# A change to a kernel

A Trainium2 kernel in Tile. Each change is traced through the code before it is run; then its result is given, and at the end why.

## The inputs

From the reference program:

~~~python
kernel_name = 'mk_prb_d2_jaxref_r8_4517a7'
~~~

The reference program's inputs, by name, type and shape:

~~~text
L0_attn_h: float32 [16, 256, 128]
L0_attn_Wqvk: float32 [128, 384]
L0_attn_Wo: float32 [128, 128]
L0_ffn_router_w: float32 [8, 128]
L0_ffn_router_b: float32 [8]
L0_ffn_W: float32 [8, 128, 256]
L0_ffn_V: float32 [8, 128, 256]
L0_ffn_W_out: float32 [8, 256, 128]
L1_attn_Wq: float32 [8, 16, 16]
L1_attn_Wk: float32 [8, 16, 16]
L1_attn_Wv: float32 [8, 16, 16]
L1_attn_W1: float32 [128, 128]
L1_attn_W2: float32 [128, 128]
L1_attn_gn_w: float32 [128]
L1_attn_gn_b: float32 [128]
L1_ffn_Wr: float32 [128, 8]
L1_ffn_br: float32 [8]
L1_ffn_W1: float32 [8, 128, 512]
L1_ffn_b1: float32 [8, 512]
L1_ffn_W2: float32 [8, 512, 128]
L1_ffn_b2: float32 [8, 128]
~~~

## The kernel

This version passes the check below. Parts that the changes do not touch are left out, as marked.

~~~python
import math
from contextlib import ExitStack
from functools import partial
import numpy as np
import concourse.bass as bass
import concourse.tile as tile
from concourse import mybir
from concourse.masks import make_identity
from concourse._compat import with_exitstack
F32 = mybir.dt.float32
BF16 = mybir.dt.bfloat16
I32 = mybir.dt.int32
# ... lines 13 to 17 left out
P = 128
# ... lines 19 to 21 left out
E = 8
CAP = 256
NCH = CAP // 128
DH = 256
H1 = 8
FF = 512
NFC = FF // P
FEW = 512
NFEW = FEW // P
# ... lines 31 to 57 left out
):
    nc = tc.nc
    B, S, D = h.shape
    N = B * S
    NT = N // P
    NBLK = NT // 4
    assert S == 2 * P and D == P
    x_dram = h.rearrange("b s d -> (b s) d").rearrange("(t p) d -> p t d", p=P)
    o_dram = out.rearrange("b s d -> (b s) d").rearrange("(t p) d -> p t d", p=P)
    const = ctx.enter_context(tc.tile_pool(name="const", bufs=1))
    xpool = ctx.enter_context(tc.tile_pool(name="xpool", bufs=1))
    w1pool = ctx.enter_context(tc.tile_pool(name="w1pool", bufs=1))
    dram = ctx.enter_context(tc.tile_pool(name="dram", bufs=1, space=DRAM))
    def bc(ap, shape):
        return ap.to_broadcast(list(shape))
# ... lines 73 to 78 left out
    ident = const.tile([P, P], F32)
# ... lines 80 to 84 left out
    before = const.tile([P, P], F32)
# ... lines 86 to 106 left out
    slots = const.tile([P, FEW], F32)
    nc.gpsimd.iota(slots, pattern=[[1, FEW]], base=0, channel_multiplier=0, allow_small_or_imprecise_dtypes=True)
# ... lines 109 to 119 left out
    carry = const.tile([P, E, NT], F32)
    nc.vector.memset(carry, 1.0)
    nc.vector.memset(carry[:, :, 0:1], 0.0)
    WR = D + E
    xtab = dram.tile([N + FEW, WR], F32)
    ytab = dram.tile([N + CAP, D], F32)
    acc = dram.tile([N + FEW, D], F32)
    big = ctx.enter_context(tc.tile_pool(name="big", bufs=1))
    wk = ctx.enter_context(tc.tile_pool(name="wk", bufs=2))
    ps = ctx.enter_context(tc.tile_pool(name="ps", bufs=8, space=PSUM))
    def bank(shape, name="sc"):
        return ps.tile(shape, F32, tag="sc", name=name)
    chain = {"on": False}
    class InOrder:
        def __init__(self, engine):
            self.engine = engine
            self.last = None
        def __getattr__(self, name):
            f = getattr(self.engine, name)
            def issue(*args, **kw):
                ins = f(*args, **kw)
                if chain["on"] and self.last is not None:
                    tc.add_manual_dep(
                        ins.ins,
                        self.last.name,
# ... lines 145 to 147 left out
                self.last = ins.ins if chain["on"] else None
                return ins
            return issue
    pe, dve, act, pool, sp = (InOrder(e) for e in (nc.tensor, nc.vector, nc.scalar, nc.gpsimd, nc.sync))
    def matmul(*args, **kw):
        return pe.matmul(*args, **kw)
    def transpose(*args):
        return pe.transpose(*args)
    def tt(o, a, b, op, eng=None):
        (eng or dve).tensor_tensor(o, a, b, op)
    xnw = big.tile([P, NT, WR], F32, tag="xnw")
    xnT = big.tile([P, N], F32)
    def ln_stats(mv, t, k):
        st = wk.tile([P, 6], F32, tag="lnst", bufs=4, name="st")
        dve.bn_stats(st, x[:, t, :])
        dve.bn_aggr(mv[:, k, :], st)
    def rsqrt_of(o, var):
# ... lines 165 to 168 left out
        pool.tensor_scalar(o.bitcast(I32), v.bitcast(I32), -0.5, 1597463007.0, ALU.mult, ALU.add)
        for _ in range(3):
            tt(z, o, o, ALU.mult, pool)
            tt(z, z, v, ALU.mult, pool)
            pool.tensor_scalar(z, z, -0.5, 1.5, ALU.mult, ALU.add)
            tt(o, o, z, ALU.mult, pool)
    def normalize(o, t, mv, rstd, k):
        dve.tensor_scalar(o, x[:, t, :], mv[:, k, 0:1], rstd[:, k : k + 1], ALU.subtract, ALU.mult)
    mv0 = big.tile([P, NT, 2], F32)
    rstd0 = big.tile([P, NT], F32)
    def transpose0(i):
        pT = bank([P, 4, P], "pT")
        for k in range(4):
            transpose(pT[:, k, :], xnw[:, 4 * i + k, 0:D], ident)
        act.copy(xnT[:, 512 * i : 512 * i + 512], pT.rearrange("p k n -> p (k n)"))
    def inverse0(i):
        ts = slice(4 * i, 4 * i + 4)
        rsqrt_of(rstd0[:, ts], mv0[:, ts, 1])
    def normalize0(i, ks):
        for t in range(4 * i + ks[0], 4 * i + ks[-1] + 1):
            normalize(xnw[:, t, 0:D], t, mv0, rstd0, t)
# ... lines 190 to 192 left out
    dve.tensor_reduce(r32, ident.rearrange("p (j r) -> p r j", j=4), AX.X, ALU.add)
# ... lines 194 to 196 left out
    dve.tensor_scalar(qm, km, 1.0 / math.sqrt(D), None, ALU.mult)
    kone = r32[:, 16:17]
    spread = w1pool.tile([H0, H0, 8], F32)
    dve.tensor_copy(spread, bc(ident[0:H0, 0:H0].unsqueeze(2), [H0, H0, 8]))
# ... lines 201 to 207 left out
    for n, c0 in ((0, 0), (1, 2 * D)):
# ... lines 209 to 212 left out
            )
    wo_sb = w1pool.tile([P, D], F32)
    for s in range(2):
        for a in range(2):
            for j in range(4):
                r, hd = 64 * s + 32 * a + 8 * j, 8 * (8 * s + 2 * j + a)
                sp.dma_start(wo_sb[r : r + 8, :], Wo[hd : hd + 8, :])
    rw_sb = w1pool.tile([E, D], F32)
    sp.dma_start(rw_sb, router_w)
    rb_sb = w1pool.tile([P, E], F32)
    sp.dma_start(rb_sb, router_b.partition_broadcast(P))
    zeros = big.tile([P, NFEW, WR], F32)
    pool.memset(zeros, 0.0)
    sp.dma_start(xtab[N : N + FEW, :].rearrange("(p r) d -> p r d", p=P), zeros)
    WV_sb = big.tile([P, 2, E, DH], F32, tag="WV")
    Wout_sb = big.tile([P, E, DH // P, D], F32)
    def zero(table, q):
        part = table[q * N // 8 : (q + 1) * N // 8, :].rearrange("(p r) d -> p r d", p=P)
        sp.dma_start(part, zeros[:, :, 0:D])
    def loads0():
        for e in range(0, E, 4):
            es = slice(e, e + 4)
            for k, src in ((0, W), (1, V)):
                for c in range(2):
                    e2 = slice(e + 2 * c, e + 2 * c + 2)
                    sp.dma_start(WV_sb[:, k, e2], src[e2].rearrange("e d f -> d e f"))
                    yield
            for c in range(2):
                e2 = slice(e + 2 * c, e + 2 * c + 2)
                sp.dma_start(Wout_sb[:, e2], W_out[e2].rearrange("e (c p) d -> p e c d", p=P))
                yield
# ... lines 244 to 247 left out
    for i, wsrc in enumerate((Wq, Wk, Wv)):
        sp.dma_start(wst[:, i, :], wsrc.rearrange("h d e -> (h d) e"))
    rW1_sb = w1pool.tile([P, D], F32)
    sp.dma_start(rW1_sb, rW1)
    rW2_sb = w1pool.tile([P, D], F32)
    sp.dma_start(rW2_sb, rW2)
    gnw_sb = w1pool.tile([P, 1], F32)
    sp.dma_start(gnw_sb, gn_w.unsqueeze(1))
    gnb_sb = w1pool.tile([P, 1], F32)
    sp.dma_start(gnb_sb, gn_b.unsqueeze(1))
    wr_sb = w1pool.tile([P, E], F32)
    sp.dma_start(wr_sb, Wr)
    br_sb = w1pool.tile([P, E], F32)
    sp.dma_start(br_sb, br.partition_broadcast(P))
    b1_sb = w1pool.tile([E * NFC, P], F32)
    sp.dma_start(b1_sb, fb1.rearrange("e (c p) -> (e c) p", p=P))
    b2_sb = w1pool.tile([E, D], F32)
    sp.dma_start(b2_sb, fb2)
# ... lines 266 to 268 left out
    def project(n):
        cols = slice(S * n, S * n + S)
        kU = wk.tile([P, 2, S], F32, tag="kU", name="kU")
        qM = wk.tile([P, 2, 2, S], F32, tag="qM", name="qM")
        pq = bank([P, 2, S], "pq")
        pk = bank([P, 2, S], "pk")
        for m, o in ((0, pq), (1, pk)):
            for s in range(2):
                matmul(o[:, s, :], lhsT=wqk[:, m, s, :], rhs=xnT[:, cols], start=True, stop=True)
        for a in range(2):
            act.activation(qM[:, :, a, :], pq, AF.Copy, scale=qm[:, a : a + 1])
        dve.tensor_scalar(kU, pk, kone, None, ALU.add)
        return kU, qM, vas[n % 3]
    def project_v(n):
        pv = bank([P, 2, P], "pv")
        for t in range(2):
            matmul(
                pv[:, t, :],
                lhsT=xnT[:, S * n + t * P : S * n + t * P + P],
                rhs=wqvk_sb[:, D : 2 * D],
# ... lines 289 to 293 left out
    def top(ops, u, js, nm):
        kU, qM, _ = ops
        banks = {j: bank([P, 512], "top") for j in js}
        todo = {j: [] for j in js}
        for j in js:
            r = slice(32 * j, 32 * j + 32)
            if u == 0:
                matmul(banks[j], lhsT=ident_bf, rhs=cmask.rearrange("p j k -> p (j k)"), start=True, stop=True)
                out = banks[j].rearrange("p (s a k) -> p s a k", s=2, a=2)
                for s in range(2):
                    for a in range(2):
                        todo[j].append((out[:, s, a], qM[r, s, a, 0:P], kU[r, s, 0:P], False, P))
            else:
# ... lines 307 to 309 left out
                for a in range(2):
                    todo[j].append((out[:, a], qM[r, s, a, P:S], kU[r, s, :], False, S))
        def after():
            for j in js:
                if u == 0:
                    o = nm[:, 0].rearrange("p (h j) -> p h j", j=4)[:, :, j]
                    i = banks[j].rearrange("p (a k) -> p a k", k=P)
                else:
                    o = nm[:, 1].rearrange("p (h j) -> p h j", j=4)[:, 2 * u - 2 : 2 * u, j]
                    i = banks[j].rearrange("p (a k) -> p a k", a=2)
                dve.tensor_reduce(o, i, AX.X, ALU.max, negate=True)
        return todo, after
    def top_rows(ops, nm):
        qM = ops[1]
        pm = bank([16, S], "pm")
        for c in range(2):
            transpose(pm[:, c * P : c * P + P], nm[:, c, :], ident)
        mT = wk.tile([16, S], F32, tag="mT", name="mT")
        dve.tensor_copy(mT, pm)
        for s in range(2):
            for a in range(2):
                h0 = 8 * s + 4 * a
                sp.dma_start(qM[16:P:32, s, a, :], mT[h0 : h0 + 4, :])
    def weights(ops, u, js, pts):
        kU, qM, _ = ops
        if u not in pts:
            pts[u] = wk.tile([P, 4, 512], F32, tag="pt1" if u == 0 else "pt0", bufs=1 if u == 0 else 2, name="pt")
        pt = pts[u]
        banks = {j: bank([P, 512], "wts") for j in js}
        todo = {j: [] for j in js}
# ... lines 340 to 348 left out
        def after():
            for j in js:
                act.activation(pt[:, j, :], banks[j], AF.Exp)
            diag = pt[:, js[0] : js[0] + 2, :]
            if u == 0:
                diag, m = diag.rearrange("p j (a q) -> p (j a) q", q=P), 8
            else:
                diag, m = diag.rearrange("p j (a q) -> p (j a) q", q=S)[:, :, 0:P], 4
            return pool.affine_select(
                out=diag,
                in_=diag,
                compare_op=ALU.is_ge,
                fill=0.0,
                base=0,
                pattern=[[0, m], [1, P]],
                channel_multiplier=-1,
            )
        return todo, after
    def together(*parts):
        todo = {}
        for t, _ in parts:
# ... lines 370 to 377 left out
    def values(ops, s, pts, num, dd):
# ... lines 379 to 396 left out
        sv = wk.tile([P, 2, S], F32, tag="sv", name="sv")
        act.copy(sv, av)
        sp.dma_start(dd[8 * s : 8 * s + 8, :].rearrange("(a j) q -> j a q", a=2), sv[2:P:32, :, :])
        for a in range(2):
            r = slice(64 * s + 32 * a, 64 * s + 32 * a + 32)
            sp.dma_start(num[r, :], sv[a:P:4, a, :])
    def denominators(dd):
        dc = wk.tile([P, 32], F32, tag="dc", name="dc")
        sp.dma_start(dc, dd.rearrange("r (c q) -> (r c) q", q=32))
        yield
        yield
        dr = wk.tile([P, 32], F32, tag="dr", name="dr")
        dve.reciprocal(dr, dc)
        di = dram.tile([H0, S], F32, tag="di", bufs=3, name="di")
        sp.dma_start(di.rearrange("r (c q) -> (r c) q", q=32), dr)
        yield
        yield
        den = wk.tile([H0, S], F32, tag="den", name="den")
        sp.dma_start(den, di)
        held["den"] = den
        yield
    def divide(num, den):
        pd = bank([P, S], "pd")
        matmul(pd, lhsT=spread.rearrange("r g d -> r (g d)"), rhs=den, start=True, stop=True)
        wv = wk.tile([P, S], F32, tag="wv", name="wv")
        tt(wv, num, pd, ALU.mult)
        return wv
    def project_out(n, wv):
        po = bank([P, 2, P], "po")
        for c in range(2):
            matmul(po[:, c, :], lhsT=wv[:, c * P : c * P + P], rhs=wo_sb, start=True, stop=True)
        t = 2 * n
        tt(x[:, t : t + 2, :], po, x[:, t : t + 2, :], ALU.add)
    idx = big.tile([P, E, NCH], I32)
    idx1 = big.tile([P, E, NFEW], I32)
    def pairwise(v, tie, nt, tags):
        vj = bc(v.unsqueeze(2), [P, nt, E, E])
        vi = bc(v.unsqueeze(3), [P, nt, E, E])
# ... lines 435 to 437 left out
        tt(g, vj, vi, ALU.is_gt)
        tt(q4, vj, vi, ALU.is_equal)
        tt(q, q, bc(tie.rearrange("p i j -> p (i j)").unsqueeze(1), [P, nt, E * E]), ALU.mult)
# ... lines 441 to 443 left out
    dve.tensor_scalar(rev, eid, -1.0, float(E), ALU.mult, ALU.add)
    lg = wk.tile([P, NT, E], F32, tag="xn1", bufs=1, name="lg")
    rwT = w1pool.tile([P, E], F32)
    def logits(i):
        plog = bank([P, 4, E], "plog")
        for k in range(4):
            t = 4 * i + k
            matmul(plog[:, k, :], lhsT=xnT[:, t * P : t * P + P], rhs=rwT, start=True, stop=True)
        tt(lg[:, 4 * i : 4 * i + 4, :], plog, bc(rb_sb.unsqueeze(1), [P, 4, E]), ALU.add)
    def load_router():
        prw = bank([P, 512], "prw")
        transpose(prw[:, 0:E], rw_sb, ident[0:E, 0:E])
        dve.tensor_copy(rwT, prw[:, 0:E])
    def choose():
        ra = wk.tile([P, 4, NT, E], F32, tag="qTm", name="ra")
        pick = ra[:, 0:2]
        eq, rest = ra[:, 2], ra[:, 3]
        val = wk.tile([P, 2, NT], F32, tag="rt", bufs=3, name="val")
        src = lg
        for k in range(2):
            dve.tensor_reduce(val[:, k, :], src, AX.X, ALU.max)
            tt(eq, src, bc(val[:, k, :].unsqueeze(2), [P, NT, E]), ALU.is_equal)
            tt(eq, eq, bc(rev.unsqueeze(1), [P, NT, E]), ALU.mult)
            yield
            at_ = wk.tile([P, NT], F32, tag="rt", bufs=3, name="at_")
            dve.tensor_reduce(at_, eq, AX.X, ALU.max)
            tt(pick[:, k], eq, bc(at_.unsqueeze(2), [P, NT, E]), ALU.is_equal)
            if k == 0:
                dve.scalar_tensor_tensor(rest, pick[:, 0], -3.0e38, lg, ALU.mult, ALU.add)
                src = rest
            yield
        asg = wk.tile([P, E, NT], F32, tag="qs", name="asg")
        tt(asg.rearrange("p e t -> p t e"), pick[:, 0], pick[:, 1], ALU.add)
        ed = wk.tile([P, NT], F32, tag="rt", bufs=3, name="ed")
        tt(ed, val[:, 1, :], val[:, 0, :], ALU.subtract)
        act.activation(ed, ed, AF.Exp)
        yield
        w0 = wk.tile([P, NT], F32, tag="rt", bufs=3, name="w0")
        dve.tensor_scalar(w0, ed, 1.0, None, ALU.add)
        dve.reciprocal(w0, w0)
        tt(ed, ed, w0, ALU.mult)
        for k, w in ((0, w0), (1, ed)):
            tt(pick[:, k], pick[:, k], bc(w.unsqueeze(2), [P, NT, E]), ALU.mult)
        yield
        tt(xnw[:, :, D : D + E], pick[:, 0], pick[:, 1], ALU.add)
        table = xtab[0:N, :].rearrange("(t p) d -> p t d", p=P)
        find = search(asg, NCH)
        for q in range(8):
            ts = slice(4 * q, 4 * q + 4)
# ... lines 493 to 499 stand in the diff
        matmul(pcnt[:, 1, :], lhsT=ones, rhs=asg_f, start=True, stop=True)
        tot = wk.tile([P, E * NT], F32, tag="qs", name="tot")
        dve.tensor_copy(tot, pcnt[:, 1, :])
        come = wk.tile([P, E * NT], F32, tag="sq", name="come")
        tt(come, pcnt[:, 0, :], asg_f, ALU.add)
        run = wk.tile([P, E, NT], F32, tag="s", name="run")
        run_f = run.rearrange("p e t -> p (e t)")
        dve.tensor_tensor_scan(run_f, carry.rearrange("p e t -> p (e t)"), tot, 0.0, ALU.mult, ALU.add)
        yield
        tt(tot, run_f, tot, ALU.subtract, pool)
        tt(come, come, tot, ALU.add, pool)
        slot_no = bc(slotc[:, 0:nch].unsqueeze(1), [P, E, nch])
        void = wk.tile([P, E, nch], F32, tag="void", bufs=1, name="void")
        tt(void, slot_no, bc(run[:, :, NT - 1 : NT], [P, E, nch]), ALU.is_ge)
        row = wk.tile([P, nch], F32, tag="row", bufs=1, name="row")
        dve.tensor_scalar(row, slotc[:, 0:nch], float(N - (P - 1)), None, ALU.add)
        tt(void, void, bc(row.unsqueeze(1), [P, E, nch]), ALU.mult)
        held["run"] = run
        yield
        yield
        pcT = bank([P, 512], "pcT")
        for h in range(2):
            transpose(pcT[:, h * P : h * P + P], come[:, h * P : h * P + P], ident)
            matmul(
                pcT[:, 2 * P + h : 2 * P + h + 1],
                lhsT=tot[0:1, h * P : h * P + P],
                rhs=ones[0:1, 0:1],
                start=True,
                stop=True,
                skip_group_check=True,
            )
        by = wk.tile([P, 2, P], F32, tag="sq", name="by")
        dve.tensor_copy(by, pcT[:, 0 : 2 * P].rearrange("p (h k) -> p h k", h=2))
        lim = wk.tile([P, 4], F32, tag="lim", bufs=1, name="lim")
        dve.tensor_copy(lim[:, 0:2], pcT[:, 2 * P : 2 * P + 2])
        tag, slot = "kT" if nch == NCH else "qTm", slots[:, 0 : nch * P]
        within = wk.tile([P, 2, nch * P], F32, tag=tag, name="within")
# ... lines 537 to 545 stand in the diff
        held["search"] = within, by, void
        yield
        yield
    def search_expert(e, nch=NCH, idx=idx):
        within, by, void = held["search"]
        pw = bank([P, nch, P], "pw")
        r = slice(32 * (e % 4), 32 * (e % 4) + 32)
        for c in range(nch):
            matmul(
                pw[:, c, :],
                lhsT=within[r, e // 4, c * P : c * P + P],
                rhs=by[r, e // 4, :],
                start=True,
                stop=True,
            )
        leq = wk.tile([P, nch, P - 1], BF16, tag="gp" if nch > NCH else "pw_g", bufs=1 if nch > NCH else 2, name="leq")
        tt(leq, pw[:, :, 0 : P - 1], bc(slotc[:, 0:nch].unsqueeze(2), [P, nch, P - 1]), ALU.is_le)
        o = wk.tile([P, nch], F32, tag="slot", name="slot")
        dve.tensor_reduce(o, leq, AX.X, ALU.add)
        tt(o, o, pw[:, :, P - 1], ALU.add)
        tt(o, o, void[:, e, :], ALU.add, pool)
# ... lines 567 to 572 stand in the diff
        xk = held["xk"][:, e % 3]
        for c in range(NCH):
            pool.indirect_dma_start(
                out=xk[:, c, :],
                out_offset=None,
                in_=xtab,
                in_offset=bass.IndirectOffsetOnAxis(ap=idx[:, e, c : c + 1], axis=0),
            )
        held[e] = [xk]
    def expert_a(e):
        xk = held[e][0]
        pxs = bank([P, CAP], "pxs")
        for c in range(NCH):
            transpose(pxs[:, c * P : c * P + P], xk[:, c, 0:D], ident)
        xsT = wk.tile([P, CAP], F32, tag="sq", name="xsT")
        act.copy(xsT, pxs)
        held[e] = [xk, xsT]
    def expert_b(e):
        xsT = held[e].pop()
        pb = bank([P, 2, CAP], "pb")
        pa = bank([P, 2, CAP], "pa")
# ... lines 594 to 597 left out
        act.activation(sb, pb, AF.Tanh, scale=0.5)
        hT = wk.tile([P, 2, CAP], F32, tag="s", name="ehT")
        dve.scalar_tensor_tensor(sb, sb, 1.0, pb, ALU.add, ALU.mult)
        dve.scalar_tensor_tensor(hT, sb, 0.5, pa, ALU.mult, ALU.mult)
        held[e].append(hT)
    def expert_c(e):
        xk, hT = held.pop(e)
        py = bank([P, 2, D], "py")
        for c in range(2):
            for f in range(2):
                matmul(
                    py[:, c, :],
                    lhsT=hT[:, f, c * P : c * P + P],
                    rhs=Wout_sb[:, e, f, :],
# ... lines 612 to 614 left out
        ys = wk.tile([P, 2, D], F32, tag="rg", name="ys")
        for c in range(2):
            act.activation(ys[:, c, :], py[:, c, :], AF.Copy, scale=xk[:, c, D + e : D + e + 1])
        held[e] = ys
    def scatter(e, c):
        pool.indirect_dma_start(
            out=ytab,
            out_offset=bass.IndirectOffsetOnAxis(ap=idx[:, e, c : c + 1], axis=0),
            in_=held[e][:, c, :],
            in_offset=None,
            compute_op=ALU.add,
        )
    def experts():
        steps = [search_expert, gather, None, expert_a, expert_b, expert_c]
        steps += [partial(scatter, c=c) for c in range(NCH)]
        for portion in range(2 * E + len(steps) - 2):
            for k in reversed(range(len(steps))):
                e, odd = divmod(portion - k, 2)
# ... lines 633 to 635 left out
    def combine(i):
        pool.dma_start(
            out=x[:, 4 * i : 4 * i + 4, :],
            in_=ytab[512 * i : 512 * i + 512, :].rearrange("(t p) d -> p t d", p=P),
            accum_op=ALU.add,
        )
        yield
    lin = np.linspace(np.log(1.0 / 512.0), np.log(1.0 / 32.0), H1)
# ... lines 644 to 647 left out
    kdec = w1pool.tile([P, H1], F32)
    wqk1 = w1pool.tile([P, 2, H1, 16], F32)
    wtok = w1pool.tile([P, 2 * D + E], F32)
    avg = w1pool.tile([P, H1], F32)
    b1T = w1pool.tile([P, E * NFC], F32)
    vms = [w1pool.tile([P, 2, 4, 4, 16], F32, name=f"vm{k}") for k in range(3)]
    prob = big.tile([P, NT, E], F32)
    gate = big.tile([P, NT, E], F32)
    retd = [dram.tile([P, 512], F32, name=f"retd{i}") for i in range(NBLK)]
    gstd = [dram.tile([H1, 512], F32, name=f"gstd{i}") for i in range(NBLK)]
    def prepare1():
        lrow = w1pool.tile([P, H1], F32)
        for hd in range(H1):
            pool.memset(lrow[:, hd : hd + 1], lng[hd])
# ... lines 662 to 666 left out
        act.activation(kdec, lrow, AF.Exp, scale=back)
        lmine = w1pool.tile([P, H1], F32)
        tt(lmine, lrow, blk16, ALU.mult)
        lcol = w1pool.tile([P, 2], F32)
        dve.tensor_reduce(lcol[:, 0:1], lmine, AX.X, ALU.add)
        dve.tensor_scalar(lcol[:, 1:2], lcol[:, 0:1], -1.0, None, ALU.mult)
        yield
        act.activation(qpow, ahead, AF.Exp, scale=lcol[:, 0:1])
        act.activation(kpow, ahead, AF.Exp, scale=lcol[:, 1:2])
        vmean = w1pool.tile([P, 1], F32)
        dve.tensor_reduce(vmean, wst[:, 2, :], AX.X, ALU.add)
        dve.tensor_scalar(vmean, vmean, 1.0 / 16.0, None, ALU.mult)
# ... lines 679 to 704 left out
    def transpose1(i, xn1):
        pT = bank([P, 4, P], "pT")
# ... lines 707 to 709 left out
    def retention_in(i):
        cols = slice(512 * i, 512 * i + 512)
        pq = bank([P, 512], "pq1")
        matmul(pq, lhsT=wqk1[:, 0].rearrange("p h e -> p (h e)"), rhs=xnT[:, cols], start=True, stop=True)
        qTm = wk.tile([P, 2, 512], F32, tag="qTm", name="qTm")
# ... lines 715 to 721 left out
    def scores1(n, ops1, s, gs):
        qTm, kT = ops1
# ... lines 724 to 732 left out
        pool.affine_select(
# ... lines 734 to 736 left out
            fill=0.0,
# ... lines 738 to 768 left out
    def retained(n, ops1, s, tok, rg):
        qTm, _ = ops1
        vm, st = tok
        pret = bank([P, S], "pret")
        for t in range(2):
            for a in range(2):
                for j in range(4):
                    matmul(
# ... lines 777 to 781 left out
                        skip_group_check=True,
                    )
        c = slice((n % 2) * S + P, (n % 2) * S + S)
        for a in range(2):
            matmul(
                pret[:, P:S],
                lhsT=st.rearrange("p h d -> p (h d)"),
                rhs=qTm[:, a, c],
                start=False,
                stop=True,
                skip_group_check=True,
            )
        half = rg[:, (n % 2) * S : (n % 2) * S + S]
        tt(
            half.rearrange("p (c n) -> p c n", c=2),
            pret.rearrange("p (c n) -> p c n", c=2),
            bc(qpow.unsqueeze(1), [P, 2, P]),
            ALU.mult,
# ... lines 800 to 803 left out
    def variance(n, sq, pvar):
        matmul(pvar[:, (n % 2) * S : (n % 2) * S + S], lhsT=avg, rhs=sq, start=True, stop=True)
    def group_std(i, rg, pvar):
        sp.dma_start(retd[i], rg)
        v8 = wk.tile([H1, 512], F32, tag="v8", bufs=1, name="v8")
        act.copy(v8, pvar)
        dv = dram.tile([H1, 512], F32, tag="dv", bufs=2, name="dv")
        sp.dma_start(dv, v8)
        yield
        yield
        vc = wk.tile([P, 32], F32, tag="vc", name="vc")
        sp.dma_start(vc, dv.rearrange("r (c q) -> (r c) q", q=32))
        yield
        yield
        vr = wk.tile([P, 32], F32, tag="vr", name="vr")
        rsqrt_of(vr, vc)
        sp.dma_start(gstd[i].rearrange("r (c q) -> (r c) q", q=32), vr)
        yield
    def gates(i):
        p = prob[:, 4 * i : 4 * i + 4, :]
        red = wk.tile([P, 4], F32, tag="red", name="red")
        dve.tensor_reduce(red, p, AX.X, ALU.max)
        tt(p, p, bc(red.unsqueeze(2), [P, 4, E]), ALU.subtract)
        act.activation(p, p, AF.Exp)
        yield
        dve.tensor_reduce(red, p, AX.X, ALU.add)
        dve.reciprocal(red, red)
        tt(p, p, bc(red.unsqueeze(2), [P, 4, E]), ALU.mult)
        g = pairwise(p, lower_eq, 4, ("pw_g", "pw_q"))
        yield
        cnt = wk.tile([P, 4, E], F32, tag="cnt", name="cnt")
        gp = wk.tile([P, 4, E, E], F32, tag="gp", bufs=1, name="gp")
        tt(gp, g, bc(p.unsqueeze(2), [P, 4, E, E]), ALU.mult, pool)
        dve.tensor_reduce(cnt, g, AX.X, ALU.add)
        dve.tensor_scalar(cnt, cnt, 1.5, None, ALU.is_lt)
        yield
        cum = wk.tile([P, 4, E], F32, tag="cum", name="cum")
        dve.tensor_reduce(cum, gp, AX.X, ALU.add)
        dve.tensor_scalar(cum, cum, TOP_P, None, ALU.is_lt)
        tt(cum, cum, cnt, ALU.max)
        tt(gate[:, 4 * i : 4 * i + 4, :], p, cum, ALU.mult)
        rows = xtab[512 * i : 512 * i + 512, :].rearrange("(t p) d -> p t d", p=P)
        sp.dma_start(rows[:, :, D:WR], gate[:, 4 * i : 4 * i + 4, :])
        yield
    def layer1(i):
# ... lines 849 to 857 left out
        xn1 = wk.tile([P, 4, D], F32, tag="xn1", bufs=1, name="xn1")
# ... lines 859 to 861 left out
        rows = xtab[512 * i : 512 * i + 512, :].rearrange("(t p) d -> p t d", p=P)
        sp.dma_start(rows[:, :, 0:D], xn1)
# ... lines 864 to 867 left out
        rg = wk.tile([P, 512], F32, tag="rg", name="rg")
# ... lines 869 to 877 left out
        tok1 = tokens(2 * i + 1)
        scores1(2 * i + 1, ops1, s1, (0, 1))
        yield
        tok1 = state(tok1)
        scores1(2 * i + 1, ops1, s1, (2, 3))
        yield
        sq0 = retained(2 * i, ops1, s0, tok0, rg)
        yield
        pvar = bank([H1, 512], "pvar")
        sq1 = retained(2 * i + 1, ops1, s1, tok1, rg)
        yield
# ... lines 889 to 895 stand in the diff
        done.add(i)
    def norms0():
        for i in range(2, NBLK + 4):
            for half in range(2):
                if i < NBLK:
                    for t in (4 * i + 2 * half, 4 * i + 2 * half + 1):
                        ln_stats(mv0, t, t)
                    if half == 1:
                        inverse0(i)
                if 2 <= i - 2 < NBLK:
                    normalize0(i - 2, (2 * half, 2 * half + 1))
                if half == 0 and 2 <= i - 3 < NBLK:
                    transpose0(i - 3)
                if half == 1 and 2 <= i - 3 < NBLK:
# ... lines 910 to 915 left out
    def load1():
        for q in range(E):
            sp.dma_start(fW1_sb[:, q, :], fW1[q])
            yield
            sp.dma_start(fW2_sb[:, q, :, :], fW2[q].rearrange("(c p) d -> p c d", p=P))
            yield
            zero(acc, q)
            yield
    NF = 8
    def after(portion, *gens):
        return [portion, [g for g in gens]]
    beside = [after(0, loads0()), after(0, norms0(), choose(), experts()), after(22, prepare1())]
    starts = [max(58 + 10 * i, (2 * i + 2) * NF + 3) for i in range(NBLK)]
    beside += [after(starts[i], combine(i)) for i in range(NBLK)]
    beside += [after(starts[i] + 4, layer1(i)) for i in range(NBLK - 1)]
    at = {"portion": 0}
    def fill():
        for start, gens in beside:
            while gens and start <= at["portion"]:
                try:
                    next(gens[0])
                    break
# ... lines 938 to 943 stand in the diff
        ops[n] = project(n)
        project_v(n)
    maxima[0] = wk.tile([P, 2, 16], F32, tag="nm", name="nm")
    for u in range(3):
        together(top(ops[0], u, (0, 1), maxima[0]), top(ops[0], u, (2, 3), maxima[0]))
    top_rows(ops[0], maxima[0])
    chain["on"] = True
    prev = None
    fW1_sb = fW2_sb = None
    for n in range(B):
        pts = {}
        num = wk.tile([P, S], F32, tag="num", name="num")
        dd = dram.tile([H0, S], F32, tag="dd", bufs=3, name="dd")
        if n + 1 < B:
            maxima[n + 1] = wk.tile([P, 2, 16], F32, tag="nm", name="nm")
        sums = denominators(prev[1]) if prev is not None else iter(())
        for u in range(3):
            for js, others in (((0, 1), (2, 3)), ((2, 3), (0, 1))):
                parts = [weights(ops[n], u, others, pts)]
                if n + 1 < B:
                    parts.insert(0, top(ops[n + 1], u, js, maxima[n + 1]))
                together(*parts)
# ... lines 966 to 972 stand in the diff
            top_rows(ops[n + 1], maxima[n + 1])
        if n + 2 < B:
            project_v(n + 2)
        values(ops[n], 0, pts, num, dd)
        if prev is not None:
            wv = divide(prev[0], held["den"])
        values(ops[n], 1, pts, num, dd)
        fill()
        if prev is not None:
            project_out(n - 1, wv)
        prev = num, dd
        fill()
        if n == 8:
# ... lines 986 to 1128 stand in the diff
                for i in range(NBLK):
                    add_gathered(i)
            for i in range(NBLK):
                dense(i, e)
# ... lines 1133 to 1145 stand in the diff
    "L0_attn_Wo",
    "L0_ffn_router_w",
    "L0_ffn_router_b",
    "L0_ffn_W",
    "L0_ffn_V",
    "L0_ffn_W_out",
    "L1_attn_Wq",
    "L1_attn_Wk",
    "L1_attn_Wv",
    "L1_attn_W1",
    "L1_attn_W2",
    "L1_attn_gn_w",
# ... lines 1158 to 1166 left out
def kernel(**inputs):
    import concourse.bacc as _bacc
    from concourse.bass_utils import run_bass_kernel_spmd as _run
    nc = _bacc.Bacc("TRN2", target_bir_lowering=False, num_devices=1)
    arrays, args = {}, []
    for name in _INS:
        a = np.ascontiguousarray(inputs[name])
        arrays[f"in_{name}_dram"] = a
        args.append(
            nc.dram_tensor(f"in_{name}_dram", a.shape, mybir.dt.from_np(a.dtype), kind="ExternalInput").ap()
        )
    for i, (shape, dtype) in enumerate(_OUTS):
        dt = mybir.dt.from_np(np.dtype(dtype))
        args.append(nc.dram_tensor(f"out_{i}_dram", shape, dt, kind="ExternalOutput").ap())
# ... lines 1181 to 1185 left out
~~~

## The check

Each version is built for the chip and then run in the instruction-level simulator with its race detector on. The run must end, and the outputs must be finite and agree with the reference within bounds. A version can fail by a data race, a semaphore race, a deadlock, NaN or inf, wrong values, a read of memory that it has not written, or a refusal by the build. The simulator fills memory that was never written with NaN and refuses most reads of bytes that still belong to an earlier tile. Tile gives a tile its slot at its first write; tiles of one tag take their slots in the order in which the code first writes them, while other ready work may be reordered; a deadlock over slots is found when the kernel is built.

## Change 1, to the kernel above

~~~diff
--- before.py
+++ after.py
@@ -493,7 +493,7 @@
             sp.dma_start(table[:, ts, :], xnw[:, ts, :])
             next(find, None)
             yield
-    def search(asg, nch):
+    def search(asg, nch, both=False):
         pcnt = bank([P, 2, E * NT], "pcnt")
         asg_f = asg.rearrange("p e t -> p (e t)")
         matmul(pcnt[:, 0, :], lhsT=before, rhs=asg_f, start=True, stop=True)
@@ -537,9 +537,10 @@
         pool.tensor_copy(lim[:, 2:4], by[:, :, P - 1])
         past = wk.tile([P, 2, nch * P], F32, tag=tag, name="past")
         for h in range(2):
-            pool.tensor_scalar(within[:, h, :], slot, lim[:, h : h + 1], None, ALU.is_ge)
-            pool.tensor_scalar(past[:, h, :], slot, lim[:, 2 + h : 3 + h], None, ALU.is_ge)
-        tt(within, within, past, ALU.subtract, pool)
+            eng = dve if both and h == 0 else pool
+            eng.tensor_scalar(within[:, h, :], slot, lim[:, h : h + 1], None, ALU.is_ge)
+            eng.tensor_scalar(past[:, h, :], slot, lim[:, 2 + h : 3 + h], None, ALU.is_ge)
+            tt(within[:, h, :], within[:, h, :], past[:, h, :], ALU.subtract, eng)
         yield
         for h in range(2):
             pool.tensor_copy(by[:, h, P - 1 : P], tile0)
@@ -567,6 +568,7 @@
         pool.tensor_copy(idx[:, e, :], o)
     held = {}
     done = set()
+    counts = big.tile([1, E], I32)
     def gather(e):
         if e == 0:
             held["xk"] = wk.tile([P, 3, NCH, WR], F32, tag="qTm", name="xk")
@@ -889,7 +891,10 @@
         variance(2 * i, sq0, pvar)
         variance(2 * i + 1, sq1, pvar)
         yield
-        later = group_std(i, rg, pvar), gates(i)
+        later = [group_std(i, rg, pvar), gates(i)]
+        if i == NBLK - 1:
+            held["later"] = later
+            return
         while later:
             later = [g for g in later if next(g, later) is not later]
             yield
@@ -938,6 +943,171 @@
                 except StopIteration:
                     gens.pop(0)
         at["portion"] += 1
+    loads = {}
+    def load_gating(i):
+        if i == 0:
+            loads["most"] = wk.tile([P, 4, 512], F32, tag="pt1", bufs=1, name="loads")
+        if i % 3 < 2:
+            rb, gs = loads["most"][:, 2 * (i % 3)], loads["most"][:, 2 * (i % 3) + 1]
+        else:
+            rb, gs = (wk.tile([P, 512], F32, tag="gs", bufs=2, name=name) for name in ("rb", "gs"))
+        sp.dma_start(rb, retd[i])
+        sp.dma_start(gs, bc(gstd[i].unsqueeze(1), [H1, 16, 512]))
+        loads[i] = rb, gs
+    def gate_in(i):
+        rb, gs = loads.pop(i)
+        cols = slice(512 * i, 512 * i + 512)
+        pg = bank([P, 512], "pg")
+        matmul(pg, lhsT=rW1_sb, rhs=xnT[:, cols], start=True, stop=True)
+        rT = wk.tile([P, 512], F32, tag="qM", name="rT")
+        dve.scalar_tensor_tensor(rT, rb, gnw_sb, gs, ALU.mult, ALU.mult)
+        dve.tensor_scalar(rT, rT, gnb_sb, None, ALU.add)
+        si = wk.tile([P, 512], F32, tag="kU", name="si")
+        act.activation(si, pg, AF.Tanh, scale=0.5)
+        dve.scalar_tensor_tensor(si, si, 1.0, pg, ALU.add, ALU.mult)
+        dve.scalar_tensor_tensor(rT, si, 0.5, rT, ALU.mult, ALU.add)
+        pgt = bank([E, 4, P], "pgt")
+        for k in range(4):
+            transpose(pgt[:, k, :], gate[:, 4 * i + k, :], ident)
+        gT = wk.tile([E, 4, P], F32, tag="sv", name="gT")
+        act.copy(gT, pgt)
+        loads[i] = rT, gT
+    def gate_out(i):
+        rT, gT = loads.pop(i)
+        xb = x[:, 4 * i : 4 * i + 4, :]
+        po = bank([P, 4, P], "po1")
+        for k in range(4):
+            matmul(
+                po[:, k, :],
+                lhsT=rT[:, k * P : k * P + P],
+                rhs=rW2_sb,
+                start=(k == 0),
+                stop=False,
+                skip_group_check=True,
+            )
+        for k in range(4):
+            matmul(po[:, k, :], lhsT=gT[:, k, :], rhs=b2_sb, start=False, stop=True, skip_group_check=True)
+        tt(xb, po, xb, ALU.add)
+    def expert(e, xT):
+        hT = wk.tile([P, NFC, 512], F32, tag="pt0", name="hT")
+        for f in range(NFC):
+            ph = bank([P, 512], "ph")
+            matmul(ph, lhsT=fW1_sb[:, e, f * P : f * P + P], rhs=xT, start=True, stop=True)
+            bias = b1T[:, e * NFC + f : e * NFC + f + 1]
+            if f % 4 == 3:
+                dve.tensor_scalar(hT[:, f, :], ph, bias, 0.0, ALU.add, ALU.max)
+            else:
+                act.activation(hT[:, f, :], ph, AF.Relu, bias=bias)
+        py = bank([P, 4, P], "py1")
+        for k in range(4):
+            for f in range(NFC):
+                matmul(
+                    py[:, k, :],
+                    lhsT=hT[:, f, k * P : k * P + P],
+                    rhs=fW2_sb[:, e, f, :],
+                    start=(f == 0),
+                    stop=(f == NFC - 1),
+                )
+        return py
+    def dense(i, e):
+        py = expert(e, xnT[:, 512 * i : 512 * i + 512])
+        for k in range(4):
+            t = 4 * i + k
+            dve.scalar_tensor_tensor(
+                x[:, t, :], py[:, k, :], gate[:, t, e : e + 1], x[:, t, :], ALU.mult, ALU.add
+            )
+    xcs = {}
+    def gather1(e):
+        if e % 3 == 0:
+            tag = ("s", "s", "qTm")[e // 3]
+            xcs["of"] = wk.tile([P, 3 if e + 1 < E - 1 else 1, NFEW, WR], F32, tag=tag, name="xc")
+        xc = xcs["of"][:, e % 3]
+        for c in range(NFEW):
+            pool.indirect_dma_start(
+                out=xc[:, c, :],
+                out_offset=None,
+                in_=xtab,
+                in_offset=bass.IndirectOffsetOnAxis(ap=idx1[:, e, c : c + 1], axis=0),
+            )
+        xcs[e] = xc
+    def gathered(e, xc):
+        pT = bank([P, NFEW, P], "pT")
+        for c in range(NFEW):
+            transpose(pT[:, c, :], xc[:, c, 0:D], ident)
+        xcT = wk.tile([P, FEW], F32, tag="kU", name="xcT")
+        act.copy(xcT, pT.rearrange("p k n -> p (k n)"))
+        py = expert(e, xcT)
+        ys = wk.tile([P, NFEW, D], F32, tag="rg", name="ys1")
+        for c in range(NFEW):
+            act.activation(ys[:, c, :], py[:, c, :], AF.Copy, scale=xc[:, c, D + e : D + e + 1])
+            pool.indirect_dma_start(
+                out=acc,
+                out_offset=bass.IndirectOffsetOnAxis(ap=idx1[:, e, c : c + 1], axis=0),
+                in_=ys[:, c, :],
+                in_offset=None,
+                compute_op=ALU.add,
+            )
+    def add_gathered(i):
+        pool.dma_start(
+            out=x[:, 4 * i : 4 * i + 4, :],
+            in_=acc[512 * i : 512 * i + 512, :].rearrange("(t p) d -> p t d", p=P),
+            accum_op=ALU.add,
+        )
+    def store(i):
+        sp.dma_start(o_dram[:, 4 * i : 4 * i + 4, :], x[:, 4 * i : 4 * i + 4, :])
+    def last():
+        for _ in denominators(prev[1]):
+            yield 1.5
+        wv = divide(prev[0], held["den"])
+        yield 1.0
+        project_out(B - 1, wv)
+        for portion, _ in enumerate(layer1(NBLK - 1)):
+            yield 1.5 if portion < 7 else 0.5
+        std, top_p = held["later"]
+        for k, _ in enumerate(top_p):
+            next(std)
+            yield 2.0
+        asg = wk.tile([P, E, NT], F32, tag="qs", name="asg1")
+        dve.tensor_scalar(asg.rearrange("p e t -> p t e"), gate, 0.0, None, ALU.is_gt)
+        next(std, None)
+        yield 1.0
+        for k, _ in enumerate(search(asg, NFEW, both=True)):
+            if "run" in held:
+                dve.tensor_copy(counts, held.pop("run")[0:1, :, NT - 1])
+            if k not in (2, 5):
+                yield (2.0, 1.5, 0.0, 3.5, 0.0)[k]
+            next(std, None)
+        for _ in std:
+            pass
+        done.add(NBLK - 1)
+        for e in range(E - 1):
+            search_expert(e, NFEW, idx1)
+            gather1(e)
+            yield 1.0
+    def turn(us):
+        while us > 0 and other:
+            cost, what, i = other[0]
+            if i not in done:
+                return
+            other.pop(0)
+            what(i)
+            us -= cost
+    def whole(i):
+        dense(i, E - 1)
+    WHOLE, IN, OUT = 7.4, 1.4, 2.0
+    other = [(WHOLE, whole, i) for i in range(4)]
+    other += [(0.0, load_gating, 0), (0.0, load_gating, 1)]
+    for i in range(NBLK):
+        if i < NBLK - 1:
+            other.append((IN, gate_in, i))
+        if i + 2 < NBLK - 1:
+            other.append((0.0, load_gating, i + 2))
+        if i > 0:
+            other.append((OUT, gate_out, i - 1))
+        if i in (3, 5):
+            other.append((WHOLE, whole, 4 + i // 5))
+    n = NBLK - 1
+    other += [(0.0, load_gating, n), (WHOLE, whole, n - 1), (IN, gate_in, n), (WHOLE, whole, n), (OUT, gate_out, n)]
     ops = {}
     maxima = {}
     for n in range(2):
@@ -966,7 +1136,7 @@
                 next(sums, None)
                 fill()
                 if n + 1 == B:
-                    fill()
+                    turn(4.0)
         if n + 2 < B:
             ops[n + 2] = project(n + 2)
         if n + 1 < B:
@@ -986,143 +1156,14 @@
             fW1_sb = big.tile([P, E, FF], F32, tag="WV", name="fW1_sb")
             fW2_sb = big.tile([P, E, NFC, D], F32, tag="xnw", name="fW2_sb")
             beside.append(after(0, load1()))
-    def gated(i):
-        rb = wk.tile([P, 512], F32, tag="rg", name="rb")
-        sp.dma_start(rb, retd[i])
-        gs = wk.tile([P, 512], F32, tag="gs", bufs=2, name="gs")
-        for hd in range(H1):
-            sp.dma_start(gs[16 * hd : 16 * hd + 16, :], gstd[i][hd].partition_broadcast(16))
-        yield
-        cols = slice(512 * i, 512 * i + 512)
-        xb = x[:, 4 * i : 4 * i + 4, :]
-        pg = bank([P, 512], "pg")
-        matmul(pg, lhsT=rW1_sb, rhs=xnT[:, cols], start=True, stop=True)
-        si = wk.tile([P, 512], F32, tag="kU", name="si")
-        act.activation(si, pg, AF.Tanh, scale=0.5)
-        dve.scalar_tensor_tensor(si, si, 1.0, pg, ALU.add, ALU.mult)
-        rT = wk.tile([P, 512], F32, tag="qM", name="rT")
-        dve.scalar_tensor_tensor(rT, rb, gnw_sb, gs, ALU.mult, ALU.mult)
-        dve.tensor_scalar(rT, rT, gnb_sb, None, ALU.add)
-        dve.scalar_tensor_tensor(rT, si, 0.5, rT, ALU.mult, ALU.add)
-        pgt = bank([E, 4, P], "pgt")
-        for k in range(4):
-            transpose(pgt[:, k, :], gate[:, 4 * i + k, :], ident)
-        gT = wk.tile([E, 4, P], F32, tag="sv", name="gT")
-        act.copy(gT, pgt)
-        yield
-        po = bank([P, 4, P], "po1")
-        for k in range(4):
-            matmul(po[:, k, :], lhsT=rT[:, k * P : k * P + P], rhs=rW2_sb, start=True, stop=False)
-            matmul(po[:, k, :], lhsT=gT[:, k, :], rhs=b2_sb, start=False, stop=True)
-        tt(xb, po, xb, ALU.add)
-        yield
-    def expert(e, xT):
-        hT = wk.tile([P, NFC, 512], F32, tag="pt0", name="hT")
-        for f in range(NFC):
-            ph = bank([P, 512], "ph")
-            matmul(ph, lhsT=fW1_sb[:, e, f * P : f * P + P], rhs=xT, start=True, stop=True)
-            bias = b1T[:, e * NFC + f : e * NFC + f + 1]
-            if f % 4 == 3:
-                dve.tensor_scalar(hT[:, f, :], ph, bias, 0.0, ALU.add, ALU.max)
-            else:
-                act.activation(hT[:, f, :], ph, AF.Relu, bias=bias)
-        py = bank([P, 4, P], "py1")
-        for k in range(4):
-            for f in range(NFC):
-                matmul(
-                    py[:, k, :],
-                    lhsT=hT[:, f, k * P : k * P + P],
-                    rhs=fW2_sb[:, e, f, :],
-                    start=(f == 0),
-                    stop=(f == NFC - 1),
-                )
-        return py
-    def dense(i, e):
-        py = expert(e, xnT[:, 512 * i : 512 * i + 512])
-        for k in range(4):
-            t = 4 * i + k
-            dve.scalar_tensor_tensor(
-                x[:, t, :], py[:, k, :], gate[:, t, e : e + 1], x[:, t, :], ALU.mult, ALU.add
-            )
-    def gather1(e):
-        xc = wk.tile([P, NFEW, WR], F32, tag="s", name="xc")
-        for c in range(NFEW):
-            pool.indirect_dma_start(
-                out=xc[:, c, :],
-                out_offset=None,
-                in_=xtab,
-                in_offset=bass.IndirectOffsetOnAxis(ap=idx1[:, e, c : c + 1], axis=0),
-            )
-        return xc
-    def gathered(e, xc):
-        pT = bank([P, NFEW, P], "pT")
-        for c in range(NFEW):
-            transpose(pT[:, c, :], xc[:, c, 0:D], ident)
-        xcT = wk.tile([P, FEW], F32, tag="kU", name="xcT")
-        act.copy(xcT, pT.rearrange("p k n -> p (k n)"))
-        py = expert(e, xcT)
-        ys = wk.tile([P, NFEW, D], F32, tag="rg", name="ys1")
-        for c in range(NFEW):
-            act.activation(ys[:, c, :], py[:, c, :], AF.Copy, scale=xc[:, c, D + e : D + e + 1])
-            pool.indirect_dma_start(
-                out=acc,
-                out_offset=bass.IndirectOffsetOnAxis(ap=idx1[:, e, c : c + 1], axis=0),
-                in_=ys[:, c, :],
-                in_offset=None,
-                compute_op=ALU.add,
-            )
-    def add_gathered(i):
-        pool.dma_start(
-            out=x[:, 4 * i : 4 * i + 4, :],
-            in_=acc[512 * i : 512 * i + 512, :].rearrange("(t p) d -> p t d", p=P),
-            accum_op=ALU.add,
-        )
-    def store(i):
-        sp.dma_start(o_dram[:, 4 * i : 4 * i + 4, :], x[:, 4 * i : 4 * i + 4, :])
-    def last():
-        yield from denominators(prev[1])
-        wv = divide(prev[0], held["den"])
-        yield
-        project_out(B - 1, wv)
-        yield
-        yield from layer1(NBLK - 1)
-        asg = wk.tile([P, E, NT], F32, tag="qs", name="asg1")
-        dve.tensor_scalar(asg.rearrange("p e t -> p t e"), gate, 0.0, None, ALU.is_gt)
-        for _ in search(asg, NFEW):
-            if "run" in held:
-                dve.tensor_copy(counts, held.pop("run")[0:1, :, NT - 1])
-            yield
-        for e in range(E - 1):
-            search_expert(e, NFEW, idx1)
-            yield
-    def whole(i):
-        dense(i, E - 1)
-        yield
-    def beside_last():
-        todo = [(i, gated(i)) for i in range(NBLK)] + [(i, whole(i)) for i in range(NBLK)]
-        active = []
-        while todo or active:
-            for item in [t for t in todo if t[0] in done][: 2 - len(active)]:
-                todo.remove(item)
-                active.append(item[1])
-            if active:
-                g = active.pop(0)
-                if next(g, held) is held:
-                    continue
-                active.append(g)
-            yield
-    counts = big.tile([1, E], I32)
     held.pop("run")
-    beside.append(after(0, last()))
-    other = beside_last()
-    while any(gens for _, gens in beside):
+    for us in last():
         fill()
-        next(other, None)
-    for _ in other:
-        pass
+        turn(us)
+    while other:
+        turn(8.0)
     chain["on"] = False
     few = [nc.values_load(counts[0:1, e : e + 1], min_val=0, max_val=N) for e in range(E - 1)]
-    xc = {e: gather1(e) for e in range(2)}
     for e in range(E - 1):
         with tc.If(few[e] > FEW) as many:
             if e == E - 2:
@@ -1133,13 +1174,11 @@
                 if e == E - 2:
                     store(i)
         with many.Else():
-            gathered(e, xc.pop(e))
+            gathered(e, xcs[e])
             if e == E - 2:
                 for i in range(NBLK):
                     add_gathered(i)
                     store(i)
-        if e + 2 < E - 1:
-            xc[e + 2] = gather1(e + 2)
 _INS = [
     "L0_attn_h",
     "L0_attn_Wqvk",
~~~

### Trace

1. The hunks, in the diff's order.
 - `search` gains `both`. The `within`/`past` arithmetic can be split between `dve` and `pool`, and the subtraction becomes per half.
 - `counts` moves up in `big`, [1, E] I32.
 - `layer1` of the last block stops early and leaves its two generators in `held["later"]`.
 - A large block is added before the loop over n: `load_gating` (tags pt1, gs), `gate_in` (qM, kU, sv, two banks), `gate_out` (one bank), `expert`/`dense` (pt0), `gather1` (s, s, qTm), `last`, `turn`, and the list `other`.
 - In the loop at `n + 1 == B` the second `fill()` becomes `turn(4.0)`.
 - The old `gated`, `beside_last` and tail loop go. The tail now runs `fill(); turn(us)`, then `turn(8.0)`, and every gather is issued before the `If`s.

2. Sizes. `search` transposes `come` in two halves of 128, so E*NT = 256 and NT = 32. That gives N = 4096, B = 16, NBLK = 8.

3. `both`. For h = 0, `dve` writes `within[:, 0, :]` and `past[:, 0, :]` and subtracts them. For h = 1, `pool` does the same. `slot`, `lim`, `within` and `past` are all in SBUF. `lim` is fully written before, and Tile orders the cross-engine reads. With `both=False` everything stays on `pool` with the same result. Closed.

4. `gate_out` flags. The bank is [P, 4, P] F32 = 2048 B, exactly one bank. k = 0 has `start=True`, which clears the written-bits of the whole bank. k = 1 to 3 with `start=False` find clear bits and overwrite their own columns. The four `gT` matmuls then add. The Trainium skill's page "PSUM — Partial Sum Buffer" names this idiom: first_mm only on the first matmul issued there, groups on disjoint columns. Closed by `start=(k == 0)`.

5. `gs` load. `bc(gstd[i].unsqueeze(1), [H1, 16, 512])` yields 8 x 16 x 512 elements onto [128, 512]. Row 16*hd + r receives `gstd[i][hd]`, as the sixteen-row copies did before. The source repeats, the destination does not. Closed for values.

6. When does `turn` first run? Inside the u/js loop at n = 15, six times, each after `weights(ops[15], u, others, pts)` and before `values(ops[15], ...)`. Which items come out? `turn` needs `i in done`.

7. What is in `done` by then? `fill` adds one to `at["portion"]` and advances each started entry by one step. There are six fills in the loop and two after it, 8 per n, so n = 15 begins at portion 120. `starts[3]` = max(88, 67) = 88, so `layer1(3)` begins at 92. Its printed tail has five yields, then about six in `while later` (`group_std` yields five times, `gates` four). Part of its head is left out, but 28 portions lie between 92 and 120, and `last` only separates portions below 7 from the rest. The starts of blocks 0 to 3 are 10 portions apart, so the earlier blocks have more room still. Blocks 0 to 3 are done by 120 on this count.

8. The six calls with us = 4.0. `other` begins with four `(7.4, whole, i)`.
 - Call 1 (u = 0): `whole(0)`, us = -3.4, stop. Calls 2, 3 and 4: `whole(1)`, `whole(2)`, `whole(3)`.
 - Call 5 (u = 2, first js): `load_gating(0)` at 0.0, `load_gating(1)` at 0.0, `gate_in(0)` leaves 2.6, `load_gating(2)` at 0.0, `gate_in(1)` leaves 1.2, `load_gating(3)` at 0.0, `gate_out(0)` leaves -0.8, stop.
 - Call 6 continues with `gate_in(2)`.

9. Does `hT`, tag pt0 with two slots, collide with `pts[1]` and `pts[2]` in calls 1 to 4? `whole(0)` and `whole(1)` precede `pts[1]`. With `pts[1]` holding one slot, `whole(2)` and `whole(3)` follow each other in the second. `pts[2]` takes that slot once `whole(3)` has finished. Each `hT` is last read by matmuls of its own `expert`, so a slot always comes free. No cycle here.

10. Does `loads["most"]`, tag pt1 with bufs=1, collide? At n = 15, u = 0 the line `pts[u] = wk.tile([P, 4, 512], F32, tag="pt1" if u == 0 ...)` makes `pts[0]`, and its `act.activation(pt[:, j, :], banks[j], AF.Exp)` takes the only slot. Its last readers are in `values(ops[n], 0, pts, ...)` and `values(ops[n], 1, pts, ...)`. The body is left out, but `pts[0]` holds the second 128 keys' weights for both s, and `pts` is passed nowhere else that consumes it. Both calls stand after the u loop. Call 5 writes the new pt1 tile before them, through `sp.dma_start(rb, retd[i])`. That DMA can get the slot only after the matmuls of `values` at n = 15.

11. Can `values` go ahead of it? `chain["on"]` is True, and each `InOrder` wrapper ties an instruction to the previous one on its engine. On PE the order is: `gate_in(0)`, `gate_in(1)`, `gate_out(0)`, the last `weights`, then `values`. `gate_out(0)` uses `lhsT=rT[...]`. `rT` is written by `dve.scalar_tensor_tensor(rT, rb, gnw_sb, gs, ...)`, and `rb` is a slice of the pt1 tile. The circle is:
 - the `rb` DMA waits for `pts[0]` to be released, i.e. for `values(15)` on PE;
 - `values(15)` comes after `gate_out(0)` on PE;
 - `gate_out(0)` needs `rT`, which needs `rb`.
 Nothing in it can move.

12. Is there a way out if the count in step 7 is slightly off? Only if `done` lacked a block in 0 to 3 through call 5, or all of them were so late that call 6 did not reach the loads either. The `SP` chain adds a second link: the DMAs out of `values` (`sp.dma_start(num[r, :], ...)`) stand behind the blocked `rb` DMA.

13. Tag qM in call 5: `ops[15]`'s qM is alive until the last `weights`, `rT` of block 0 takes the other slot, and `rT` of block 1 waits for `gate_out(0)`'s matmuls. Those stand on PE behind only `pg` and `pgt` of block 1, which do not need that `rT`. By itself no cycle.

14. The rest, briefly. `xcs` tiles: e = 0-2 and 3-5 in the two slots of "s", e = 6 in qTm, each of 3*4*136*4 = 6528 B or less; the total space cannot be formed from the printed lines. `xcs[e]` is set for e = 0 to 6 before the `If`s. `counts` is written once, by the `held.pop("run")` in `last`; the earlier "run" is popped before. These close.

15. Weighing: the slot cycle on pt1 follows from fixed program order and is met on every schedule, at build time in the slot allocation. No value or race fault stands ahead of it. The forecast is a deadlock over the single pt1 slot.

Verdict before the run: it deadlocks (chance of passing: 10 in 100).

### Result

The version deadlocked.

~~~text
DeadlockException: Deadlock detected!
Tile loads_5444 (needed by I-5445, InstDMACopy from kernel.py::140) is waiting for a slot of tag 'pt1' of pool 'wk' (bufs=1); all of that tag's slots are held by pt_5116.
Tile si_5474 (needed by I-5475, InstActivation from kernel.py::140) is waiting for a slot of tag 'kU' of pool 'wk' (bufs=2); all of that tag's slots are held by kU_4666, si_5454.
If the tiles on a line above must be live at the same time, raise bufs= for their tag or give some of them another tag.
  line 1220, in kernel: with tile.TileContext(nc) as tc:
~~~

## Trying a fix

Steps 10 and 11 found it: loads_5444 is the new 'pt1' tile, and pt_5116 is `pts[0]` at n = 15. The 'kU' line follows from it: si_5454 awaits `rb`. Loads must come after `values`; `u < 2` admits only the four `whole` calls.

~~~diff
--- before.py
+++ after.py
@@ -1136,5 +1136,5 @@
                 next(sums, None)
                 fill()
-                if n + 1 == B:
+                if n + 1 == B and u < 2:
                     turn(4.0)
         if n + 2 < B:
~~~

Four calls remain, and each can take at most one `whole`, since 7.4 exceeds 4.0. The first load therefore comes in the tail, after both `values` calls, when 'pt1', 'kU' and 'qM' can come free. No `hT` is asked for while `pts[1]` and `pts[2]` hold both 'pt0' slots. The risk left is a second fault in the tail, such as a left-out use of 'pt1' or 'gs' in `layer1`, or wrong values in the new gating. Chance of passing: 77 in 100.

The patched version passed the check.

The run confirms that the circle over the single `pt1` slot is gone; the patched version was not run on a chip. The patch cures the fault and keeps the four `whole` items in the loop. It gives up the gating work of calls 5 and 6, which moves to the tail. The cause's "Loads must come after `values`" is stricter than the fault needs: the circle closes because work that needs `rb`, such as `gate_out(0)`, stands ahead of `values`. A separate tag for the loads would break this circle too, but no run tried it, and whether another tag then blocks rests partly on left-out lines.

## Why change 1 failed

The rule, from the message and the code: when all slots of a tag are held, a new tile of it waits for the last reader of one of the holders; this deadlocks if the last reader of every holder is kept, by engine order or by data, behind work that needs the new tile. Here `pt1` has one slot and one holder. Before the change, `rb` used tag `rg`, and `gated` was issued only in the tail, after both `values` calls of n = 15, so no gating load competed for `pt1` in the loop.

On a chip. The build stops while the instructions are being ordered, so no program exists and nothing reaches a chip.

The trace in hindsight. The forecast was right, for the real cause. Steps 8, 10 and 11 decided it, and they hold: the reset budget puts `load_gating(0)` in call 5, the `pt1` slot is then taken, and PE order closes the circle.

Step 10 rested on the left-out body of `values` for the last readers of `pts[0]`, and step 7 on the left-out head of `layer1`; the result agrees with both. It also settles the doubt of step 12, whether enough blocks were in `done`. The `kU` line was not foreseen, but it follows from the same stalled `rT`. Step 9's finding of no `pt0` cycle agrees with the message, and the patched version, which keeps calls 1 to 4, passed.

To carry over. When a cost budget interleaves later work into a loop whose engines are kept in program order, run the budget call by call, including whether overspending carries over. Where an item asks for a tag whose slots are all held, check that at least one holder's last reader does not wait, by engine order or by data, for work that needs the new tile.
